# A change to a kernel

A Trainium2 kernel in Tile for eight cores. Each change is traced through the code before it is run; then its result is given, and at the end why.

## The reference

~~~python
import numpy as np
import jax
import jax.numpy as jnp
def _softmax(x, axis=-1):
    return jax.nn.softmax(x, axis=axis)
def _gelu(x):
    return jax.nn.gelu(x, approximate=True)
def _silu(x):
    return jax.nn.silu(x)
def _sigmoid(x):
    return jax.nn.sigmoid(x)
def _layernorm(x, axis=-1, eps=1e-05):
    m = jnp.mean(x, axis=axis, keepdims=True)
    v = jnp.var(x, axis=axis, keepdims=True)
    return (x - m) / jnp.sqrt(v + eps)
def _scatter_add(tgt, idx, src, axis=0):
    return tgt.at[idx].add(src)
def _segment_sum(src, seg, n):
    return jax.ops.segment_sum(src, seg, n)
kernel_name = 'mk_xattn_ffn_d1_seqx_r2_a7e938'
def setup_float32(seed: int=0):
    np.random.seed(seed)
    _w = jnp.asarray
    def _rec_inputs():
        import jax
        import jax.numpy as jnp
        _rk = jax.random.key(0)
        x = -0.0002928 + 1 * jax.random.normal(jax.random.fold_in(_rk, 1), (8, 1024, 512), jnp.float32)
        _lenS = 1024 - jax.random.randint(jax.random.fold_in(_rk, 7), (8,), 0, max(1, 1024 // 4) + 1, jnp.int32)
        _lenS2 = 64 - jax.random.randint(jax.random.fold_in(_rk, 8), (8,), 0, max(1, 64 // 4) + 1, jnp.int32)
        _ctx_1024P = jax.random.normal(jax.random.fold_in(_rk, 11), (8, 16, 512), jnp.float32)
        _ctx_1024c = jax.random.dirichlet(jax.random.fold_in(_rk, 511), 0.3 * jnp.ones((16,), jnp.float32), (8, 64))
        _ctx_1024t = jnp.einsum('bsk,bkd->bsd', _ctx_1024c, _ctx_1024P)
        _ctx_1024t = _ctx_1024t * jax.lax.rsqrt(jnp.mean(jnp.square(_ctx_1024t)) + 1e-12) * 0.953939
        ctx_1024 = 4.13588e-05 + 0.999923 * (_ctx_1024t + 0.3 * jax.random.normal(jax.random.fold_in(_rk, 611), (8, 64, 512), jnp.float32))
        return (x, ctx_1024)
    x, ctx_1024 = _rec_inputs()
    def _L0_xattn_setup():
        import jax, jax.numpy as jnp
        import numpy as np
        EMBED_DIM = 512
        NUM_HEADS = 16
        HEAD_DIM = EMBED_DIM // NUM_HEADS
        key = jax.random.key(0)
        ks = jax.random.split(key, 11)
        B, Q, K = (4, 512, 1024)
        s = 1.0 / np.sqrt(EMBED_DIM)
        return {'query': jax.random.normal(ks[0], (B, Q, EMBED_DIM), jnp.float32), 'key': jax.random.normal(ks[1], (B, K, EMBED_DIM), jnp.float32), 'value': jax.random.normal(ks[2], (B, K, EMBED_DIM), jnp.float32), 'Wq': jax.random.normal(ks[3], (EMBED_DIM, EMBED_DIM), jnp.float32) * s, 'bq': jnp.zeros((EMBED_DIM,), jnp.float32), 'Wk': jax.random.normal(ks[4], (EMBED_DIM, EMBED_DIM), jnp.float32) * s, 'bk': jnp.zeros((EMBED_DIM,), jnp.float32), 'Wv': jax.random.normal(ks[5], (EMBED_DIM, EMBED_DIM), jnp.float32) * s, 'bv': jnp.zeros((EMBED_DIM,), jnp.float32), 'Wo': jax.random.normal(ks[6], (EMBED_DIM, EMBED_DIM), jnp.float32) * s, 'bo': jnp.zeros((EMBED_DIM,), jnp.float32)}
    _L0_xattn_all = _L0_xattn_setup()
    _L0_xattn_in = {k: v for k, v in _L0_xattn_all.items() if k in ('Wq', 'bq', 'Wk', 'bk', 'Wv', 'bv', 'Wo', 'bo')}
    del _L0_xattn_all
    def _L0_ffn_setup():
        import jax, jax.numpy as jnp
        import numpy as np
        B, N, D = (4, 1024, 512)
        SPARSITY = 0.01
        key = jax.random.key(0)
        k1, k2, k3 = jax.random.split(key, 3)
        x = jax.random.normal(k1, (B, N, D), dtype=jnp.float32)
        spatial = jax.random.normal(k2, (D, D), dtype=jnp.float32) * 0.02
        freq = jnp.fft.fft(spatial, axis=-1)
        k = int(D * SPARSITY)
        mag = jnp.abs(freq)
        kth = jax.lax.top_k(mag, k)[0][:, -1:]
        w_sparse = jnp.where(mag >= kth, freq, 0.0 + 0j)
        bias = jax.random.normal(k3, (D,), dtype=jnp.float32) * 0.01
        return {'x': x, 'w_freq_real': jnp.real(w_sparse).astype(jnp.float32), 'w_freq_imag': jnp.imag(w_sparse).astype(jnp.float32), 'bias': bias}
    _L0_ffn_all = _L0_ffn_setup()
    _L0_ffn_in = {k: v for k, v in _L0_ffn_all.items() if k in ('w_freq_real', 'w_freq_imag', 'bias')}
    del _L0_ffn_all
    return {'x': x, 'ctx_1024': ctx_1024, 'L0_xattn_Wq': _L0_xattn_in['Wq'], 'L0_xattn_bq': _L0_xattn_in['bq'], 'L0_xattn_Wk': _L0_xattn_in['Wk'], 'L0_xattn_bk': _L0_xattn_in['bk'], 'L0_xattn_Wv': _L0_xattn_in['Wv'], 'L0_xattn_bv': _L0_xattn_in['bv'], 'L0_xattn_Wo': _L0_xattn_in['Wo'], 'L0_xattn_bo': _L0_xattn_in['bo'], 'L0_ffn_w_freq_real': _L0_ffn_in['w_freq_real'], 'L0_ffn_w_freq_imag': _L0_ffn_in['w_freq_imag'], 'L0_ffn_bias': _L0_ffn_in['bias']}
def reference_float32(x, ctx_1024, L0_xattn_Wq, L0_xattn_bq, L0_xattn_Wk, L0_xattn_bk, L0_xattn_Wv, L0_xattn_bv, L0_xattn_Wo, L0_xattn_bo, L0_ffn_w_freq_real, L0_ffn_w_freq_imag, L0_ffn_bias):
    import jax
    import jax.numpy as jnp
    def _L0_xattn_ref(query, key, value, Wq, bq, Wk, bk, Wv, bv, Wo, bo):
        import jax, jax.numpy as jnp
        import numpy as np
        EMBED_DIM = 512
        NUM_HEADS = 16
        HEAD_DIM = EMBED_DIM // NUM_HEADS
        B = query.shape[0]
        q = query @ Wq.T + bq
        k = key @ Wk.T + bk
        v = value @ Wv.T + bv
        q = q.reshape(B, -1, NUM_HEADS, HEAD_DIM)
        k = k.reshape(B, -1, NUM_HEADS, HEAD_DIM)
        v = v.reshape(B, -1, NUM_HEADS, HEAD_DIM)
        scores = jnp.einsum('bqhd,bkhd->bhqk', q, k) / np.sqrt(HEAD_DIM).astype(np.float32)
        probs = jax.nn.softmax(scores, axis=-1)
        out = jnp.einsum('bhqk,bkhd->bqhd', probs, v)
        out = out.reshape(B, -1, EMBED_DIM)
        return out @ Wo.T + bo
    def _L0_ffn_ref(x, w_freq_real, w_freq_imag, bias):
        import jax, jax.numpy as jnp
        import numpy as np
        B, N, D = (4, 1024, 512)
        SPARSITY = 0.01
        w = jax.lax.complex(w_freq_real, w_freq_imag)
        x_freq = jnp.fft.fft(x, axis=-1)
        y_freq = jnp.einsum('bnd,do->bno', x_freq, w)
        y = jnp.real(jnp.fft.ifft(y_freq, axis=-1))
        return y + bias
    x = x + _L0_xattn_ref(_layernorm(x, axis=-1), ctx_1024, ctx_1024, L0_xattn_Wq, L0_xattn_bq, L0_xattn_Wk, L0_xattn_bk, L0_xattn_Wv, L0_xattn_bv, L0_xattn_Wo, L0_xattn_bo)
    x = x + _L0_ffn_ref(_layernorm(x, axis=-1), L0_ffn_w_freq_real, L0_ffn_w_freq_imag, L0_ffn_bias)
    return x
_drawn_inputs = setup_float32
def setup_float32(seed=0):
    import zlib
    import numpy as np
    out = dict(_drawn_inputs(seed))
    spreads = {'L0_xattn_bq': (0.0, 0.394),
     'L0_xattn_bk': (0.0, 0.8),
     'L0_xattn_bv': (0.0, 0.1),
     'L0_xattn_bo': (0.0, 0.1)}
    factors = {'L0_ffn_bias': 8.0}
    for name, (base, spread) in spreads.items():
        noise = np.random.default_rng([zlib.crc32(name.encode()), seed]).standard_normal(out[name].shape)
        drawn = base * np.exp(spread * noise) if base else spread * noise
        out[name] = jnp.asarray(drawn.astype(out[name].dtype))
    for name, factor in factors.items():
        out[name] = (out[name] * factor).astype(out[name].dtype)
    return out
def setup_inputs():
    return {k: jnp.asarray(v).astype(jnp.bfloat16) for k, v in setup_float32(0).items()}
def reference(**inputs):
    out = reference_float32(**{k: v.astype(jnp.float32) for k, v in inputs.items()})
    return jax.tree.map(lambda v: v.astype(jnp.bfloat16), out)
~~~

## The kernel

This version passes the check below.

~~~python
import ml_dtypes
import numpy as np
from concourse import bass, mybir
from concourse.libnrt import ArmIdentity, get_fabric
BF = mybir.dt.bfloat16
F32 = mybir.dt.float32
ET = mybir.EngineType
AF = mybir.ActivationFunctionType
OP = mybir.AluOpType
D = 512
ISQ = 1.0 / float(np.sqrt(32.0))
WS = ("Wq", "Wk", "Wv", "Wo")
PE_COL = 1.0 / 1950
R_LO, R_HI = 1e-30, 1e20
XN_ENG = {"DVE": 0.33}
def input_shard_spec():
    return {"L0_xattn_" + k: (("core_a", "core_b"), "hbm") for k in WS}
def rank0_of(arm):
    base = arm.logical - arm.logical % 8
    for k in range(128):
        a = ArmIdentity(k, n=128)
        if a.logical == base:
            return a.pa
def dft_tables():
    n = np.arange(D)
    ang = 2.0 * np.pi * (np.outer(n, n) % D) / D
    c, s = np.cos(ang), np.sin(ang)
    c1, s1 = c.copy(), s.copy()
    c1[0], s1[0] = 0.0, 0.0
    f1 = np.zeros((8, 128, 4, 192))
    for r in range(8):
        rows = np.array([t * 128 + 16 * r + i for t in range(4) for i in range(16)])
        blk = np.concatenate([c1[:, rows], s1[:, rows], -c1[:, rows]], axis=1)
        f1[r] = blk.reshape(4, 128, 192).transpose(1, 0, 2)
    f2 = np.concatenate([c[:, 0:257], s[:, 1:256]], axis=1).reshape(4, 128, D).transpose(1, 0, 2) / D
    return f1.astype(ml_dtypes.bfloat16), f2.astype(ml_dtypes.bfloat16)
class Op:
    def __init__(self, name, engs, fn, deps=(), prio=0.0, ready=0.0, alloc=None, uses=()):
        self.name, self.engs, self.fn, self.prio, self.ready = name, engs, fn, prio, ready
        self.deps, self.alloc, self.uses = list(deps), alloc, list(uses)
CHUNKS = [(0, 1), (1, 1), (2, 2), (4, 1), (5, 1), (6, 1), (7, 1)]
ORDER = """
    warm0 wWk st0 wWq wWke:A wWqe:A wWv wWo warm1 wWve:D rs0 st1 wWoe:A xn0 bq bqe bW tWq tWk tWv ctx xT0 rs1 xn1
    st2 ctxe0 xT0e:A xT1 xT1e:D loads st3 ctxe1 q01 qe01:D rs2 q00 q11 q10 qe00:A k ke1 xn3 xT3 xT3e:A xn2 qe11:D
    qe10:D xT2 ke0 xb1 v s10 s00 ve1 xb2 s02 xT2e:A q20 ex00 s12 ve0 ex02 av0 nm0 q21 ex10 qe20:A s21 s20 qe21:D tWo
    ex12 ex21 ex20 xb4 av1 A0 A1 s23 aT0 aT0e:A nm1 aT1 aT1e:A A2 st4 A3 s22 tW Ae:A st5 wo1 st6 xb5 rs3 xn4 rs4
    ex23 M xT4 ex22 re1 rb1 x1T1 xn5 xb0 Me st7 xT5 xT4e:A xT5e:A wo0 rs5 x1T1e:A re0 av2 nm2 q31 qe31:D xn6 q30
    qe30:A xc0 q41 qe41:A q40 qe40:D av3 s32 ex32 xc1 aT2 rs6 aT2e:D s30 nm3 Mall ex30 f10 fi10 x1T0 s42 av4 nm4 s40
    wo2 xT6 rb0 x1T0e:D re2 ex42 aT4 aT4e:D ex40 xn7 f00 xT6e:A fi00 rb2 q50 xc2 av5 x1T2 q51 nm5 wo4 re4 xc4 qe50:A
    s50 aT5 x1T2e:A qe51:A ex50 s52 ex52 f20 fi20 xT7 aT5e:A av6 x1T4 wo5 xT7e:A x1T4e:A xb6 nm6 f40 re5 aT6 xc5 rb4
    fi40 aT6e:D rb5 q60 qe60:D aT3 q61 x1T5 x1T5e:A wo6 f50 qe61:A re6 aT3e:A x1T6 s62 xc6 ex62 xb7 fi50 s60 wo3
    ex60 rb6 x1T6e:D xb3 re3 av7 nm7 f60 fi60 x1T3 f6256 fi6256 x1T3e:A aT7 aT7e:D xc3 f30 rb3 fi30 wo7 re7 xc7 rb7
    x1T7+11 x1T7e:D f70+7 guard fi70 f7256 fi7256
"""
def kernel(tc, ins, outs):
    nc = tc.nc
    out = outs[0]
    x = ins["x"]
    ctx = ins["ctx_1024"]
    fab = get_fabric()
    f1_np, f2_np = dft_tables()
    ident_d = nc.inline_tensor(np.eye(128).astype(ml_dtypes.bfloat16), name="ident_c")
    f1_d = nc.inline_tensor(f1_np.reshape(8, 128, 768), name="f1_c")
    f2_d = nc.inline_tensor(f2_np.reshape(128, 2048), name="f2_c")
    pid = nc.partition_id([ET.SP])
    with (
        tc.sbuf_pool(name="const", bufs=1) as cp,
        tc.sbuf_pool(name="work", bufs=4) as wp,
        tc.sbuf_pool(name="slow", bufs=1) as zp,
        tc.psum_pool(name="psm", bufs=6) as psm,
        tc.psum_pool(name="psa", bufs=1) as psa,
    ):
        ident = cp.tile([128, 128], BF, name="ident")
        wn = {k: cp.tile([128, 256], BF, name=f"n{k}") for k in WS}
        ws = {k: cp.tile([128, 2, 128], BF, name=f"s{k}") for k in WS}
        ctxn = cp.tile([64, D], BF, name="ctxn")
        xp = [cp.tile([128, 1, D], BF, name=f"x{j}") for j in range(2)]
        xp += [cp.tile([128, 2, D], BF, name=f"xp{c}") for c in range(1, 4)]
        xt = [xp[0][:, 0, :], xp[1][:, 0, :]] + [xp[2 + c][:, u, :] for c in range(3) for u in range(2)]
        wr = cp.tile([128, 4, D], BF, name="wr")
        wi = cp.tile([128, 4, D], BF, name="wi")
        f1 = cp.tile([128, 4, 192], BF, name="f1")
        f2 = cp.tile([128, 4, D], BF, name="f2")
        brow = {k: cp.tile([1, D], BF, name="b" + k) for k in ("bq",)}
        bbc = {k: cp.tile([128, D], BF, name="b" + k) for k in ("bv", "bo", "fb")}
        def wload(eng, k):
            eng.dma_start(out=wn[k][:], in_=ins["L0_xattn_" + k][:, :])
        def xload(eng, i):
            n = 1 if i < 2 else 2
            j = i if i < 2 else 2 * (i - 1)
            eng.dma_start(out=xp[i][:], in_=x[bass.ds(pid, 1), j * 128:(j + n) * 128, :].rearrange("a (c p) i -> p (a c) i", p=128))
        def row(nm):
            return ins[nm][:].rearrange("(a n) -> a n", a=1)
        nc.scalar.dma_start(out=ident[:], in_=ident_d[:, :])
        wload(nc.scalar, "Wq")
        wload(nc.scalar, "Wk")
        wload(nc.gpsimd, "Wv")
        wload(nc.gpsimd, "Wo")
        for k in ("bq",):
            nc.gpsimd.dma_start(out=brow[k][:], in_=row("L0_xattn_" + k))
        xload(nc.sync, 0)
        xload(nc.sync, 1)
        nc.sync.dma_start(out=ctxn[:], in_=ctx[bass.ds(pid, 1), :, :].rearrange("a k d -> k (a d)"))
        xload(nc.sync, 2)
        def late_loads(e):
            def load(out, in_):
                d = nc.sync.dma_start(out=out, in_=in_)
                for k in WS:
                    tc.add_manual_dep(d.ins, evac[k].ins.name,
                                      mybir.DependencyInfo(mybir.DependencyClass.Sync, mybir.DependencyReason.DATA),
                                      reason="the weights go first")
            def fl(t, name):
                load(t[:], ins[name][:, :].rearrange("(c p) i -> p c i", p=128))
            def xl(i):
                j = 2 * (i - 1)
                load(xp[i][:], x[bass.ds(pid, 1), j * 128:(j + 2) * 128, :].rearrange("a (c p) i -> p (a c) i", p=128))
            load(bbc["bv"][:], row("L0_xattn_bv").to_broadcast([128, D]))
            load(f1[:].rearrange("p a b -> p (a b)"), f1_d[bass.ds(pid, 1), :, :].rearrange("a p f -> p (a f)"))
            fl(wr, "L0_ffn_w_freq_real")
            fl(wi, "L0_ffn_w_freq_imag")
            load(bbc["bo"][:], row("L0_xattn_bo").to_broadcast([128, D]))
            load(f2[:].rearrange("p a b -> p (a b)"), f2_d[:, :])
            xl(3)
            load(bbc["fb"][:], row("L0_ffn_bias").to_broadcast([128, D]))
            xl(4)
        nc.scalar.preload_act_table_set("natural_log_exp_and_others")
        eps = cp.tile([128, 1], F32, name="eps")
        nc.gpsimd.memset(eps[:], 1e-5)
        ones = cp.tile([1, 128], BF, name="ones")
        nc.gpsimd.memset(ones[:], 1.0)
        junk = cp.tile([128, D], BF, name="junk")
        warm = cp.tile([128, D], BF, name="warm")
        nc.vector.memset(warm[:], 0.0)
        kbd = cp.tile([128, 4, 2, 128], BF, name="kbd")
        nc.vector.memset(kbd[:], 0.0)
        vbd = cp.tile([128, 8, 66], BF, name="vbd")
        nc.vector.memset(vbd[:], 0.0)
        nc.vector.memset(vbd[0:64, :, 32:33], 1.0)
        nc.vector.memset(vbd[64:128, :, 65:66], 1.0)
        Mall = cp.tile([128, 4, D], BF, name="Mall")
        mine = cp.tile([64, D], BF, name="mine")
        stage = [cp.tile([128, D], BF, name=f"st{j}") for j in range(8)]
        land = cp.tile([128, 7, 8, D], BF, name="land")
        xb = [cp.tile([128, D], BF, name=f"xb{j}") for j in range(8)]
        wT = {k: cp.tile([128, 4, 2, 2, 128], BF, name="t" + k) for k in WS}
        ctxT = cp.tile([128, 4, 2, 64], BF, name="ctxT")
        bqc = cp.tile([128, 4], F32, name="bqc")
        AT = cp.tile([128, 4, 128], BF, name="AT")
        ps, sb, evac, pad = {}, {}, {}, {}
        ops = []
        def new(pool, key, shape, dt):
            if pool == "psa":
                ps[key] = psa.tile(shape, dt, name="psa_t")
                return ps[key]
            n = int(np.prod(shape[1:]))
            ap = psm.tile([128, D], F32, name="psm_t")[:]
            for _ in range(pad.get(key, 0)):
                nc.tensor.matmul(ap[:, 0:128], lhsT=warm[:, 0:128], rhs=warm[:, 0:128], start=True, stop=True)
            if dt == BF:
                ap = ap.bitcast(BF)
            ap = ap[0:shape[0], 0:n]
            if len(shape) == 3:
                ap = ap.rearrange("p (a b) -> p a b", a=shape[1])
            ps[key] = ap
            return ap
        def add(name, engs, cost, fn, deps=(), prio=0.0, ready=0.0, alloc=None, uses=()):
            if isinstance(engs, str):
                engs = {engs: cost}
            if alloc:
                alloc = (alloc, name)
                uses = [name] + list(uses)
            ops.append(Op(name, engs, fn, deps, prio, ready, alloc, uses))
        def move(e, o, i):
            return nc.vector.tensor_copy(o, i) if e == "DVE" else nc.scalar.copy(o, i)
        EVB = {"DVE": 0.34, "ACT": 0.48}
        def transpose_op(name, rows, dst, deps, prio, ready=0.0, cols=128):
            def pe(e):
                t = new("psm", name, [128, 4, cols], BF)
                for i, r in enumerate(rows()):
                    nc.tensor.transpose(t[:, i, :], r, ident[0:cols, 0:cols])
            add(name, "PE", cols * 4 * PE_COL, pe, list(deps) + (["warm1"] if name == "xT0" else []), prio, ready, alloc="psm")
            add(name + "e", EVB, 0, lambda e: move(e, dst(), ps[name][:]), [name], prio, uses=[name])
        def warm_pe(e, n=6):
            t = new("psm", "warm0", [128, D], F32) if n == 6 else ps["warm0"]
            for _ in range(n):
                nc.tensor.matmul(t, lhsT=warm[:, 0:128], rhs=warm[:], start=True, stop=True)
        add("warm0", "PE", 2.7, warm_pe, [], -20, 0.4, alloc="psm")
        add("warm1", "PE", 1.0, lambda e: warm_pe(e, 4), ["wWo", "warm0"], -20, uses=["warm0"])
        for w, k in enumerate(WS):
            def w_pe(e, k=k):
                t = new("psm", "w" + k, [128, 2, 128], BF)
                for i in range(2):
                    nc.tensor.transpose(t[:, i, :], wn[k][:, i * 128:(i + 1) * 128], ident[:])
            add("w" + k, "PE", 0.22, w_pe, ["warm0"], ready=(3.1, 3.3, 3.8, 4.4)[w], alloc="psm")
            add("w" + k + "e", {"DVE": .22, "ACT": .33}, 0,
                lambda e, k=k: evac.__setitem__(k, move(e, ws[k][:], ps["w" + k])), ["w" + k], uses=["w" + k])
        def w_bcast(e):
            with tc.collective(replica_groups=[list(range(8))], shared_outs=[wT[k][:] for k in WS], sems=4) as cc:
                incs = [cc.remote_dma_broadcast_einops(wT[k][:].rearrange("p a b t o -> p (a b) (t o)"),
                                                       ws[k][:].rearrange("p t o -> p (t o)"), remote_sem=cc.sems[n],
                                                       repeat="R p f -> S p R f") for n, k in enumerate(WS)]
                for n, k in enumerate(WS):
                    cc.wait_inc(cc.sems[n], incs[n], acquire=[wT[k][:]])
        add("bW", "POOL", 0.2, w_bcast, ["w" + k + "e" for k in WS])
        for n, k in enumerate(WS):
            add("t" + k, "DMA", 1.45 if n else 1.2, lambda e: None, ["t" + WS[n - 1] if n else "bW"])
        add("loads", "SP", 0.0, late_loads, ["w" + k + "e" for k in WS])
        add("tW", "POOL", 0.1, lambda e: None, ["tWo"])
        def ctx_pe(e):
            t = new("psm", "ctx", [128, 4, 64], BF)
            for i in range(4):
                nc.tensor.transpose(t[:, i, :], ctxn[:, i * 128:(i + 1) * 128], ident[0:64, 0:64])
        add("ctx", "PE", 0.22, ctx_pe, [], -8.4, 4.8, alloc="psm")
        add("ctxe0", {"ACT": .28}, 0, lambda e: move(e, ctxT[:, :, 0, :], ps["ctx"][:]), ["ctx"], -9, uses=["ctx"])
        add("ctxe1", {"ACT": .28}, 0, lambda e: move(e, ctxT[:, :, 1, :], ps["ctx"][:]), ["ctx"], -9, uses=["ctx"])
        def bq_pe(e):
            t = new("psm", "bq", [128, 4], F32)
            for i in range(4):
                nc.tensor.matmul(t[:, i:i + 1], lhsT=brow["bq"][:, i * 128:(i + 1) * 128], rhs=ones[:, 0:1],
                                 start=True, stop=True)
        add("bq", "PE", 0.18, bq_pe, [], -8.4, 4.8, alloc="psm")
        add("bqe", "DVE", 0.1, lambda e: nc.vector.tensor_copy(bqc[:], ps["bq"][:]), ["bq"], -9, uses=["bq"])
        def k_pe(e):
            t = new("psm", "k", [128, 4, 64], F32)
            for o in range(4):
                for i in range(4):
                    nc.tensor.matmul(t[:, o, :], lhsT=wT["Wk"][:, o, i // 2, i % 2, :], rhs=ctxT[:, i, 0, :],
                                     start=(i == 0), stop=(i == 3))
        def k_evac(hs):
            def fn(e):
                for h in hs:
                    dst = kbd[32 * h:32 * h + 32, :, h // 2, (h % 2) * 64:(h % 2) * 64 + 64]
                    src = ps["k"][32 * h:32 * h + 32, :, :]
                    if e == "ACT":
                        nc.scalar.mul(dst, src, ISQ)
                    else:
                        nc.vector.tensor_scalar(dst, src, ISQ, None, OP.mult)
            return fn
        add("k", "PE", 0.6, k_pe, ["ctxe0"] + ["tWk"], -7, alloc="psm")
        add("ke0", "DVE", 0.7, k_evac((0, 2)), ["k"], -7, uses=["k"])
        add("ke1", "ACT", 0.75, k_evac((1, 3)), ["k"], -7, uses=["k"])
        def v_pe(e):
            t = new("psm", "v", [128, D], F32)
            for i in range(4):
                nc.tensor.matmul(t[:], lhsT=ctxT[:, i, :, :].rearrange("p a k -> p (a k)"), rhs=wT["Wv"][:, :, i // 2, i % 2, :],
                                 start=(i == 0), stop=(i == 3))
        def v_evac(h):
            def half(t, p):
                return t[p].rearrange("p (u a d) -> p u a d", u=8, a=2)[:, :, h, :]
            p = slice(64 * h, 64 * h + 64)
            nc.vector.tensor_tensor(vbd[p, :, 33 * h:33 * h + 32], half(ps["v"], p), half(bbc["bv"], p), OP.add)
        add("v", "PE", 2048 * PE_COL, v_pe, ["ctxe0", "ctxe1"] + ["tWv"], 5, alloc="psm")
        for h in range(2):
            add(f"ve{h}", "DVE", 0.35, lambda e, h=h: v_evac(h), ["v"], 5, 11.5, uses=["v"])
        def spec1(k):
            def fn(e):
                if k == 0:
                    new("psm", "A0", [128, 4, 128], F32)
                for d in range(4):
                    nc.tensor.matmul(ps["A0"][:, k, :], lhsT=wr[:, d, k * 128:(k + 1) * 128], rhs=f1[:, d, 0:128],
                                     start=(d == 0), stop=False)
                for d in range(4):
                    nc.tensor.matmul(ps["A0"][:, k, :], lhsT=wi[:, d, k * 128:(k + 1) * 128], rhs=f1[:, d, 64:192],
                                     start=False, stop=(d == 3))
            return fn
        for k in range(4):
            add(f"A{k}", "PE", 1024 * PE_COL, spec1(k), [f"A{k - 1}"] if k else [], 6 + .1 * k, 15.1,
                alloc=None if k else "psm", uses=[] if not k else ["A0"])
        add("Ae", {"DVE": .6, "ACT": .48}, 0, lambda e: move(e, AT[:], ps["A0"][:]), ["A3"], 6, uses=["A0"])
        def spec2(e):
            t = new("psm", "M", [64, D], F32)
            for a, (lo, hi) in enumerate(((0, 257), (257, 512))):
                for k in range(4):
                    nc.tensor.matmul(t[:, lo:hi], lhsT=AT[:, k, a * 64:(a + 1) * 64], rhs=f2[:, k, lo:hi],
                                     start=(k == 0), stop=(k == 3))
        qs = cp.tile([64, 256], F32, name="qs")
        def spec_e(e):
            p = ps["M"]
            nc.vector.tensor_copy(qs[:, 0:255], p[:, 257:512])
            nc.vector.tensor_copy(mine[:, 0:257:256], p[:, 0:257:256])
            nc.vector.tensor_tensor(mine[:, 1:256], p[:, 1:256], qs[:, 0:255], OP.add)
            nc.vector.tensor_tensor(mine[:, 511:256:-1], p[:, 1:256], qs[:, 0:255], OP.subtract)
        def bcast(e):
            with tc.collective(replica_groups=[list(range(8))], shared_outs=[Mall[:]], sems=1) as cc:
                inc = cc.remote_dma_broadcast_einops(Mall[:], mine[:], remote_sem=cc.sems[0],
                                                     repeat="R (t i) c -> S (R i) t c",
                                                     sizes={"t": 4, "i": 16})
                cc.wait_inc(cc.sems[0], inc, acquire=[Mall[:]])
        add("M", "PE", 2048 * PE_COL, spec2, ["Ae"], 6, 16.9, alloc="psm")
        add("Me", "DVE", 1.12, spec_e, ["M"], 6, uses=["M"])
        add("Mall", "POOL", 3.2, bcast, ["Me"], 6)
        XREADY = (3.5, 4.3, 5.5, 5.5, 17.6, 17.6, 19.0, 19.0)
        T = 4.7
        CH = list(CHUNKS)
        chunk_of = {j0 + u: (c, u) for c, (j0, n) in enumerate(CH) for u in range(n)}
        def st1(e, c, u, j):
            st = wp.tile([128, 6], F32, name="st")
            nc.vector.bn_stats(st[:], xt[j])
            nc.vector.bn_aggr(sb["mv", c][:, u, :], st[:])
        def rs1(e, c, lo, hi):
            rs = sb["rs", c][:, lo:hi, :]
            nc.scalar.activation(rs, sb["mv", c][:, lo:hi, 1:2], AF.Ln, bias=eps[:])
            nc.scalar.activation(rs, rs, AF.Exp, scale=-0.5)
        def xn(e, c, u, j):
            sb["xn", j] = wp.tile([128, D], BF, name="xn")
            eng = nc.vector if e == "DVE" else nc.gpsimd
            eng.tensor_scalar(sb["xn", j][:], xt[j], sb["mv", c][:, u, 0:1], sb["rs", c][:, u, :],
                              OP.subtract, OP.mult)
        def xb_f(e, j):
            nc.gpsimd.tensor_tensor(xb[j][:], xt[j], bbc["bo"][:], OP.add)
        def q_pe(e, c, n, h):
            t = new("psm", f"q{c}{h}", [128, 2, n], F32)
            for a in range(2):
                o = 2 * h + a
                for i in range(4):
                    nc.tensor.matmul(t[:, a, :], lhsT=wT["Wq"][:, o, i // 2, i % 2, :],
                                     rhs=sb["xT", c][:, i, :], start=(i == 0), stop=(i == 3))
        def q_ev(e, c, n, h):
            t, d = ps[f"q{c}{h}"], sb["qT", c][:, 2 * h:2 * h + 2, :]
            if e == "DVE":
                nc.vector.tensor_tensor(d, t, bqc[:, 2 * h:2 * h + 2].unsqueeze(2).to_broadcast([128, 2, n]), OP.add)
            else:
                for a in range(2):
                    nc.scalar.activation(d[:, a, :], t[:, a, :], AF.Identity, bias=bqc[:, 2 * h + a:2 * h + a + 1])
        def s_pe(e, c, n, o, w):
            t = new("psm", f"s{c}{o}", [128, 2 * w, n], F32)
            for a in range(2 * w):
                nc.tensor.matmul(t[:, a, :], lhsT=kbd[:, o + a // 2, a % 2, :], rhs=sb["qT", c][:, o + a // 2, :],
                                 start=True, stop=True)
        def s_ex(e, c, o, w):
            nc.scalar.activation(sb["ex", c][:, 2 * o:2 * o + 2 * w, :], ps[f"s{c}{o}"], AF.Exp)
        for c, (j0, nt) in enumerate(CH):
            b, n = j0 * T, nt * 128
            bl, bq_ = (-7, -7.6) if c == 0 else (b, b)
            sb["mv", c] = cp.tile([128, nt, 2], F32, name=f"mv{c}")
            sb["rs", c] = cp.tile([128, nt, 1], F32, name=f"rs{c}")
            sb["xT", c] = cp.tile([128, 4, n], BF, name=f"xT{c}")
            sb["qT", c] = cp.tile([128, 4, n], BF, name=f"qT{c}")
            sb["ex", c] = cp.tile([128, 8, n], BF, name=f"ex{c}")
            for u in range(nt):
                j = j0 + u
                add(f"st{j}", "DVE", 0.8, lambda e, c=c, u=u, j=j: st1(e, c, u, j), ["xn1"] if j > 1 else [], bl - 3, XREADY[j])
                add(f"xn{j}", XN_ENG, 0, lambda e, c=c, u=u, j=j: xn(e, c, u, j), [f"rs{c}"], bl - 2.5)
                add(f"xb{j}", "POOL", 1.35, lambda e, j=j: xb_f(e, j), [], b + 8, max(XREADY[j], 15.6))
                transpose_op(f"xT{j}",
                             lambda j=j: [sb["xn", j][:, i * 128:(i + 1) * 128] for i in range(4)],
                             lambda c=c, u=u: sb["xT", c][:, :, u * 128:u * 128 + 128], [f"xn{j}"], bl - 1.5)
            add(f"rs{c}", "ACT", 0.43, lambda e, c=c, nt=nt: rs1(e, c, 0, nt), [f"st{j0 + u}" for u in range(nt)])
            for h in range(2):
                add(f"q{c}{h}", "PE", 8 * n * PE_COL, lambda e, c=c, n=n, h=h: q_pe(e, c, n, h),
                    [f"xT{j0 + u}e" for u in range(nt)] + ["tWq"], bq_ + h, alloc="psm")
                add(f"qe{c}{h}", {"DVE": .06 + .27 * nt, "ACT": .4 + .16 * nt}, 0,
                    lambda e, c=c, n=n, h=h: q_ev(e, c, n, h), [f"q{c}{h}", "bqe"], bq_ + h, uses=[f"q{c}{h}"])
            w = 2 // nt
            for o in range(0, 4, w):
                add(f"s{c}{o}", "PE", 2 * w * n * PE_COL, lambda e, c=c, n=n, o=o, w=w: s_pe(e, c, n, o, w),
                    [f"qe{c}{o // 2}", "ke0", "ke1"], b + 1 + o * .5, alloc="psm")
                add(f"ex{c}{o}", "ACT", 0.48, lambda e, c=c, o=o, w=w: s_ex(e, c, o, w),
                    [f"s{c}{o}"], b + 1 + o * .5, uses=[f"s{c}{o}"])
        def av(e, j):
            t = new("psa", f"av{j}", [128, 2, 512], F32)
            c, o = chunk_of[j][0], chunk_of[j][1] * 128
            for u in range(8):
                nc.tensor.matmul(t[:, u // 4, (u % 4) * 66:(u % 4) * 66 + 66], lhsT=sb["ex", c][:, u, o:o + 128],
                                 rhs=vbd[:, u, :], start=True, stop=True)
        rcs = cp.tile([128, 8, 2, 8], F32, name="rcs")
        okl = cp.tile([128, 128], F32, name="okl")
        okh = cp.tile([128, 128], F32, name="okh")
        nok = cp.tile([128, 1], F32, name="nok")
        bad = cp.tile([128, 1], F32, name="bad")
        landb = cp.tile([128, 7], F32, name="landb")
        badb = cp.tile([128, 8], BF, name="badb")
        nc.gpsimd.memset(landb[:], 0.0)
        def norm(e, j):
            pv = ps[f"av{j}"][:, :, 0:264].rearrange("p a (h e) -> p a h e", e=33)
            rc = rcs[:, j, :, :].unsqueeze(3)
            nc.vector.reciprocal(rc, pv[:, :, :, 32:33])
            at = sb["at", j] = wp.tile([128, D], BF, name="at")
            nc.vector.tensor_tensor(at[:].rearrange("p (a h e) -> p a h e", a=2, h=8), pv[:, :, :, 0:32],
                                    rc.to_broadcast([128, 2, 8, 32]), OP.mult)
        def wo(e, j):
            t = new("psm", f"wo{j}", [128, D], F32)
            for i in range(4):
                nc.tensor.matmul(t[:], lhsT=sb["aT", j][:, i, :], rhs=wT["Wo"][:, :, i // 2, i % 2, :], start=(i == 0), stop=(i == 3))
        def resid(e, j):
            sb["x1", j] = wp.tile([128, D], BF, name="x1")
            sm = sb["sm", j] = wp.tile([128, 1], F32, name="sm")
            nc.vector.scalar_tensor_tensor(sb["x1", j][:], ps[f"wo{j}"][:], 1.0, xb[j][:], OP.mult, OP.add, accum_out=sm[:])
        def x1b(e, j):
            sb["x1b", j] = wp.tile([128, D], BF, name="x1b")
            nc.vector.tensor_tensor(sb["x1b", j][:], sb["x1", j][:], bbc["fb"][:], OP.add)
        def rs2(e, j):
            rs = sb["rs2", j] = wp.tile([128, 1], F32, name="rs2")
            em = wp.tile([128, 1], F32, name="em")
            sq = wp.tile([128, 1], F32, name="sq")
            nc.scalar.activation(em[:], sb["sm", j][:], AF.Square, scale=1.0 / D)
            nc.scalar.activation(em[:], em[:], AF.Identity, scale=-1.0, bias=eps[:])
            nc.scalar.activation(junk[:], sb["x1", j][:], AF.Square, accum_out=sq[:])
            nc.scalar.activation(rs[:], sq[:], AF.Ln, scale=1.0 / D, bias=em[:])
            nc.scalar.activation(rs[:], rs[:], AF.Exp, scale=-0.5)
        def tr_dst(nm, j):
            sb[nm, j] = wp.tile([128, 4, 128], BF, name=nm)
            return sb[nm, j][:]
        def parts(j):
            return [(0, 512)] if j < 6 else [(0, 256), (256, 512)]
        def ffn(e, j, lo, hi):
            t = new("psm", f"f{j}{lo}", [128, D], F32)
            for i in range(4):
                nc.tensor.matmul(t[:, lo:hi], lhsT=sb["x1T", j][:, i, :], rhs=Mall[:, i, lo:hi], start=(i == 0), stop=(i == 3))
        def final(e, j, lo, hi):
            nc.vector.scalar_tensor_tensor(stage[j][:, lo:hi], ps[f"f{j}{lo}"][:, lo:hi], sb["rs2", j][:],
                                           sb["x1b", j][:, lo:hi], OP.mult, OP.add)
        for j in range(8):
            b, c = j * T + 4, chunk_of[j][0]
            add(f"av{j}", "PE", 528 * PE_COL, lambda e, j=j: av(e, j), ["ve0", "ve1"] + [f"ex{c}{o}" for o in range(0, 4, 2 // CH[c][1])],
                b, alloc="psa")
            add(f"nm{j}", "DVE", 0.89, lambda e, j=j: norm(e, j), [f"av{j}"], b, uses=[f"av{j}"])
            transpose_op(f"aT{j}", lambda j=j: [sb["at", j][:, i * 128:(i + 1) * 128] for i in range(4)],
                         lambda j=j: tr_dst("aT", j), [f"nm{j}"], b + 1)
            add(f"wo{j}", "PE", 2048 * PE_COL, lambda e, j=j: wo(e, j), [f"aT{j}e"] + ["tWo"],
                b + 2, alloc="psm")
            add(f"re{j}", "DVE", 0.62, lambda e, j=j: resid(e, j), [f"wo{j}", f"xb{j}"], b + 2, uses=[f"wo{j}"])
            add(f"rb{j}", "ACT", 1.25, lambda e, j=j: rs2(e, j), [f"re{j}"], b + 3)
            add(f"xc{j}", "DVE", 0.34, lambda e, j=j: x1b(e, j), [f"re{j}"], b + 3.5)
            transpose_op(f"x1T{j}", lambda j=j: [sb["x1", j][:, i * 128:(i + 1) * 128] for i in range(4)],
                         lambda j=j: tr_dst("x1T", j), [f"re{j}"], b + 3)
            for lo, hi in parts(j):
                add(f"f{j}{lo}", "PE", 4 * (hi - lo) * PE_COL, lambda e, j=j, lo=lo, hi=hi: ffn(e, j, lo, hi),
                    [f"x1T{j}e", "Mall"], b + 4, alloc="psm")
                add(f"fi{j}{lo}", "DVE", 0.1 + 0.56 * (hi - lo) / 512, lambda e, j=j, lo=lo, hi=hi: final(e, j, lo, hi),
                    [f"f{j}{lo}", f"rb{j}", f"xc{j}"], b + 4, uses=[f"f{j}{lo}"])
        def guard(e):
            rv = rcs[:].rearrange("p j a h -> p (j a h)")
            nc.vector.tensor_scalar(okl[:], rv, R_LO, None, OP.is_ge)
            nc.vector.scalar_tensor_tensor(okh[:], rv, R_HI, okl[:], OP.is_le, OP.mult)
            nc.vector.tensor_reduce(nok[:], okh[:], mybir.AxisListType.X, OP.add)
            nc.vector.tensor_scalar(bad[:], nok[:], -1.0, 128.0, OP.mult, OP.add)
            nc.vector.tensor_copy(badb[:, 7:8], bad[:])
        add("guard", "DVE", 1.2, guard, [f"nm{j}" for j in range(8)], 7 * T + 7.2)
        steps = {o.name: o for o in ops}
        done = set()
        with tc.manual_schedule(engines={ET.PE, ET.DVE, ET.Activation, ET.Pool}):
            for tok in ORDER.split():
                n, _, k = tok.partition("+")
                n, _, e = n.partition(":")
                pad[n] = int(k or 0)
                o = steps[n]
                assert done.issuperset(o.deps), n
                o.fn({"D": "DVE", "A": "ACT", "": next(iter(o.engs))}[e])
                done.add(n)
        assert len(done) == len(ops)
        last = [n.partition("+")[0] for n in ORDER.split() if n[:2] == "fi" or n == "guard"]
        pieces = [(int(n[2]), int(n[3:]), hi) for n in last if n != "guard" for lo, hi in parts(int(n[2])) if lo == int(n[3:])]
        flag_at = min(last.index("guard") + 1, len(pieces))
        with tc.collective(replica_groups=[list(range(8))], shared_outs=[land[:], landb[:]], sems=len(pieces) + 1) as cc:
            sems = cc.sems
            for arm in tc.SwitchCoreId(engines=[ET.Pool], n=128):
                r = arm.logical % 8
                d = rank0_of(arm)
                if r != 0:
                    m = fab.get_dma_mask(arm.pa.rid, int(arm.pa.se_id), d.rid, int(d.se_id))
                    for n, (j, lo, hi) in enumerate(pieces + [(None, 0, 0)]):
                        if n == flag_at:
                            cc.remote_dma(landb[:, r - 1:r], bad[:], remote_sem=sems[-1],
                                          pid=d.pnc, routing_id=d.rid, dma_engine_mask=m)
                        if j is None:
                            break
                        cc.remote_dma(land[:, r - 1, j, lo:hi], stage[j][:, lo:hi], remote_sem=sems[n],
                                      pid=d.pnc, routing_id=d.rid, dma_engine_mask=m)
                else:
                    cc.wait_entry_barrier(synchronizes=[land[:], landb[:]])
                    for n, (j, lo, hi) in enumerate(pieces + [(None, 0, 0)]):
                        if n == flag_at:
                            cc.wait_inc(sems[-1], 80, acquire=[landb[:]])
                        if j is None:
                            break
                        cc.wait_inc(sems[n], 80, acquire=[land[:, :, j, lo:hi]])
        for arm in tc.SwitchCoreId(engines=[ET.SP], n=128):
            if arm.logical % 8 == 0:
                for j, lo, hi in pieces:
                    nc.sync.dma_start(out=out[0, j * 128:(j + 1) * 128, lo:hi], in_=stage[j][:, lo:hi])
                    nc.sync.dma_start(out=out[1:8, j * 128:(j + 1) * 128, lo:hi].rearrange("b p d -> p b d"),
                                      in_=land[:, :, j, lo:hi])
        onec = cp.tile([128, 1], BF, name="onec")
        nc.gpsimd.memset(onec[:], 1.0)
        nc.vector.tensor_copy(badb[:, 0:7], landb[:])
        pf = psm.tile([128, D], F32, name="psm_t")
        nc.tensor.matmul(pf[0:1, 0:8], lhsT=onec[:], rhs=badb[:], start=True, stop=True)
        cnt = cp.tile([1, 1], F32, name="cnt")
        flag = cp.tile([1, 1], mybir.dt.int32, name="flag")
        nc.vector.tensor_reduce(cnt[:], pf[0:1, 0:8], mybir.AxisListType.X, OP.add)
        nc.vector.tensor_scalar(flag[:], cnt[:], 0.0, None, OP.is_gt)
        unsafe = nc.values_load(flag[0:1, 0:1], engines=[ET.SP, ET.PE, ET.DVE, ET.Activation, ET.Pool], min_val=0, max_val=1)
        with tc.If(unsafe > 0):
            with tc.For_i(0, 8, 1) as bi:
                nc.sync.dma_start(out=ctxn[:], in_=ctx[bass.ds(bi, 1), :, :].rearrange("a k d -> k (a d)"))
                ctx_pe("")
                for a in range(2):
                    nc.vector.tensor_copy(ctxT[:, :, a, :], ps["ctx"])
                k_pe("")
                k_evac((0, 1, 2, 3))("DVE")
                v_pe("")
                v_evac(0)
                v_evac(1)
                with tc.For_i(0, 1024, 128) as ti:
                    xz = xp[0][:, 0, :]
                    nc.sync.dma_start(out=xz, in_=x[bass.ds(bi, 1), bass.ds(ti, 128), :].rearrange("a p i -> p (a i)"))
                    xt[0] = xz
                    CH[0] = (0, 1)
                    for k in ("xT", "qT", "ex"):
                        sb[k, 0] = sb[k, 6]
                    st1("DVE", 0, 0, 0)
                    st1("DVE", 0, 0, 0)
                    rs1("ACT", 0, 0, 1)
                    xn("DVE", 0, 0, 0)
                    xb_f("POOL", 0)
                    def flip(dst, src):
                        t = new("psm", "flip", [128, 4, 128], BF)
                        for i in range(4):
                            nc.tensor.transpose(t[:, i, :], src[:, i * 128:(i + 1) * 128], ident[:])
                        nc.vector.tensor_copy(dst, t)
                    flip(sb["xT", 0][:], sb["xn", 0][:])
                    for h in range(2):
                        q_pe("", 0, 128, h)
                        q_ev("ACT", 0, 128, h)
                    sc = psa.tile([128, 2, 512], F32, name="psa_t")
                    for o in range(4):
                        nc.tensor.matmul(sc[:, o // 2, (o % 2) * 256:(o % 2) * 256 + 256], lhsT=sb["qT", 0][:, o, :],
                                         rhs=kbd[:, o, :, :].rearrange("p a k -> p (a k)"), start=True, stop=True)
                    mx = zp.tile([128, 16], F32, name="mx")
                    sh = wr[:].rearrange("p a b -> p (a b)").bitcast(F32).rearrange("p (h k) -> p h k", k=64)
                    pz = wi[:].rearrange("p a b -> p (a b)")[:, 0:1024]
                    sv = sc[:].rearrange("p a (h k) -> p (a h) k", k=64)
                    nc.vector.tensor_reduce(mx[:], sv, mybir.AxisListType.X, OP.max)
                    nc.vector.tensor_tensor(sh, sv, mx[:].unsqueeze(2).to_broadcast([128, 16, 64]), OP.subtract)
                    nc.scalar.activation(pz, sh.rearrange("p h k -> p (h k)"), AF.Exp)
                    for g in range(2):
                        flip(sb["ex", 0][:, 4 * g:4 * g + 4, :], pz[:, g * 512:(g + 1) * 512])
                    av("", 0)
                    norm("", 0)
                    sb["aT", 0] = wp.tile([128, 4, 128], BF, name="aT")
                    flip(sb["aT", 0][:], sb["at", 0][:])
                    wo("", 0)
                    resid("", 0)
                    rs2("", 0)
                    x1b("", 0)
                    sb["x1T", 0] = wp.tile([128, 4, 128], BF, name="x1T")
                    flip(sb["x1T", 0][:], sb["x1", 0][:])
                    ffn("", 0, 0, 512)
                    oz = stage[0] = xp[1][:, 0, :]
                    final("", 0, 0, 512)
                    nc.sync.dma_start(out=out[bass.ds(bi, 1), bass.ds(ti, 128), :].rearrange("a p i -> p (a i)"), in_=oz)
~~~

## The check

Each version is built for the chip and then run in the instruction-level simulator with its race detector on. The run must end, and the outputs must be finite and agree with the reference within bounds. A version can fail by a data race, a semaphore race, a deadlock, NaN or inf, wrong values, a read of memory that it has not written, or a refusal by the build. The simulator fills memory that was never written with NaN and refuses most reads of bytes that still belong to an earlier tile. Tile gives a tile its slot at its first write; tiles of one tag take their slots in the order in which the code first writes them, while other ready work may be reordered; a deadlock over slots is found when the kernel is built.

## Change 1, to the kernel above

~~~diff
--- before.py
+++ after.py
@@ -25,13 +25,11 @@
     n = np.arange(D)
     ang = 2.0 * np.pi * (np.outer(n, n) % D) / D
     c, s = np.cos(ang), np.sin(ang)
-    c1, s1 = c.copy(), s.copy()
-    c1[0], s1[0] = 0.0, 0.0
-    f1 = np.zeros((8, 128, 4, 192))
+    f1 = np.zeros((8, 128, 2, 256))
     for r in range(8):
         rows = np.array([t * 128 + 16 * r + i for t in range(4) for i in range(16)])
-        blk = np.concatenate([c1[:, rows], s1[:, rows], -c1[:, rows]], axis=1)
-        f1[r] = blk.reshape(4, 128, 192).transpose(1, 0, 2)
+        blk = [m[0:256, rows[par::2]] for par in range(2) for m in (c, -s, s, c)]
+        f1[r] = np.concatenate(blk, axis=1).reshape(2, 128, 256).transpose(1, 0, 2)
     f2 = np.concatenate([c[:, 0:257], s[:, 1:256]], axis=1).reshape(4, 128, D).transpose(1, 0, 2) / D
     return f1.astype(ml_dtypes.bfloat16), f2.astype(ml_dtypes.bfloat16)
 class Op:
@@ -40,17 +38,17 @@
         self.deps, self.alloc, self.uses = list(deps), alloc, list(uses)
 CHUNKS = [(0, 1), (1, 1), (2, 2), (4, 1), (5, 1), (6, 1), (7, 1)]
 ORDER = """
-    warm0 wWk st0 wWq wWke:A wWqe:A wWv wWo warm1 wWve:D rs0 st1 wWoe:A xn0 bq bqe bW tWq tWk tWv ctx xT0 rs1 xn1
-    st2 ctxe0 xT0e:A xT1 xT1e:D loads st3 ctxe1 q01 qe01:D rs2 q00 q11 q10 qe00:A k ke1 xn3 xT3 xT3e:A xn2 qe11:D
-    qe10:D xT2 ke0 xb1 v s10 s00 ve1 xb2 s02 xT2e:A q20 ex00 s12 ve0 ex02 av0 nm0 q21 ex10 qe20:A s21 s20 qe21:D tWo
-    ex12 ex21 ex20 xb4 av1 A0 A1 s23 aT0 aT0e:A nm1 aT1 aT1e:A A2 st4 A3 s22 tW Ae:A st5 wo1 st6 xb5 rs3 xn4 rs4
-    ex23 M xT4 ex22 re1 rb1 x1T1 xn5 xb0 Me st7 xT5 xT4e:A xT5e:A wo0 rs5 x1T1e:A re0 av2 nm2 q31 qe31:D xn6 q30
-    qe30:A xc0 q41 qe41:A q40 qe40:D av3 s32 ex32 xc1 aT2 rs6 aT2e:D s30 nm3 Mall ex30 f10 fi10 x1T0 s42 av4 nm4 s40
-    wo2 xT6 rb0 x1T0e:D re2 ex42 aT4 aT4e:D ex40 xn7 f00 xT6e:A fi00 rb2 q50 xc2 av5 x1T2 q51 nm5 wo4 re4 xc4 qe50:A
-    s50 aT5 x1T2e:A qe51:A ex50 s52 ex52 f20 fi20 xT7 aT5e:A av6 x1T4 wo5 xT7e:A x1T4e:A xb6 nm6 f40 re5 aT6 xc5 rb4
-    fi40 aT6e:D rb5 q60 qe60:D aT3 q61 x1T5 x1T5e:A wo6 f50 qe61:A re6 aT3e:A x1T6 s62 xc6 ex62 xb7 fi50 s60 wo3
-    ex60 rb6 x1T6e:D xb3 re3 av7 nm7 f60 fi60 x1T3 f6256 fi6256 x1T3e:A aT7 aT7e:D xc3 f30 rb3 fi30 wo7 re7 xc7 rb7
-    x1T7+11 x1T7e:D f70+7 guard fi70 f7256 fi7256
+    warm0 wWq wWk st0 wWqe:A wWv st1 wWve:A wWo rs0 warm1 wWoe:A wWke:D rs1 xn0 bW loads bq st3 xT0 tWq ctx xT0e:A
+    xn1 ctxe1 bqe st2 xT1 ctxe0 tWk q00 xT1e:D q01 rs2 q10 qe00:A tWv xn3 q11 qe01:D qe10:A xn2 xT3 qe11:D k xT3e:D
+    tWo xT2 ke1 ke0 v xT2e:A s00 tW ve1 s12 ex00 s02 ve0 q21 ex12 ex02 s10 A5:D qe21:A av0 q20 nm0 ex10 s22 A6:D
+    A4:G qe20:A av1 aT0 A7:D s23 ex22 s20 xb1 nm1 s21 ex23 A0 aT0e:A A1 A2 ex20 aT1 xb0 st4 A3 ex21 wo0 aT1e:A Ae:D
+    rs3 xb5 st6 av3 wo1 xn4 rs5 nm3 xb6 xT4 M xT4e:A re1 xb7 re0 q30 rb1 aT3 Me x1T0 q31 xb3 qe30:A av2 xc0 x1T1
+    aT3e:A xn6 s30 x1T0e:D x1T1e:A xT6 Mall xc1 wo3 ex30 xT6e:D nm2 qe31:A q51 rb0 re3 s32 q50 qe51:D x1T3 ex32 st7
+    aT2 x1T3e:A s52 xb2 f10 aT2e:D rb3 qe50:D st5 wo2 xb4 ex52 fi10 rs4 s50 xc3 rs6 f30 re2 ex50 xn7 rb2 x1T2 xn5
+    xT7 fi30 f00 xc2 x1T2e:A av6 xT7e:A fi00 f20 nm6 q61 fi20 q60 qe61:A aT6 qe60:D av4 aT6e:A xT5 nm4 s60 xT5e:A
+    s62 wo6 ex60 ex62 q41 re6 aT4 q40 xc6 aT4e:A qe41:D av7 rb6 qe40:D x1T6 nm7 wo4 x1T6e:A s42 re4 s40 ex42 f60 xc4
+    ex40 x1T4 fi60 f6256 rb4 x1T4e:D av5 fi6256 aT7 f40 nm5 aT7e:D aT5 fi40 wo7 aT5e:A guard wo5 re7 re5 x1T7 rb7
+    x1T7e:D x1T5 xc7 f7256 xc5 x1T5e:A f70 fi7256 rb5 f50 fi70 fi50
 """
 def kernel(tc, ins, outs):
     nc = tc.nc
@@ -60,7 +58,7 @@
     fab = get_fabric()
     f1_np, f2_np = dft_tables()
     ident_d = nc.inline_tensor(np.eye(128).astype(ml_dtypes.bfloat16), name="ident_c")
-    f1_d = nc.inline_tensor(f1_np.reshape(8, 128, 768), name="f1_c")
+    f1_d = nc.inline_tensor(f1_np.reshape(8, 128, 512), name="f1_c")
     f2_d = nc.inline_tensor(f2_np.reshape(128, 2048), name="f2_c")
     pid = nc.partition_id([ET.SP])
     with (
@@ -79,7 +77,8 @@
         xt = [xp[0][:, 0, :], xp[1][:, 0, :]] + [xp[2 + c][:, u, :] for c in range(3) for u in range(2)]
         wr = cp.tile([128, 4, D], BF, name="wr")
         wi = cp.tile([128, 4, D], BF, name="wi")
-        f1 = cp.tile([128, 4, 192], BF, name="f1")
+        f1 = cp.tile([128, 2, 256], BF, name="f1")
+        wf = cp.tile([128, 4, 2, D], BF, name="wf")
         f2 = cp.tile([128, 4, D], BF, name="f2")
         brow = {k: cp.tile([1, D], BF, name="b" + k) for k in ("bq",)}
         bbc = {k: cp.tile([128, D], BF, name="b" + k) for k in ("bv", "bo", "fb")}
@@ -109,15 +108,15 @@
                     tc.add_manual_dep(d.ins, evac[k].ins.name,
                                       mybir.DependencyInfo(mybir.DependencyClass.Sync, mybir.DependencyReason.DATA),
                                       reason="the weights go first")
-            def fl(t, name):
-                load(t[:], ins[name][:, :].rearrange("(c p) i -> p c i", p=128))
             def xl(i):
                 j = 2 * (i - 1)
                 load(xp[i][:], x[bass.ds(pid, 1), j * 128:(j + 2) * 128, :].rearrange("a (c p) i -> p (a c) i", p=128))
             load(bbc["bv"][:], row("L0_xattn_bv").to_broadcast([128, D]))
             load(f1[:].rearrange("p a b -> p (a b)"), f1_d[bass.ds(pid, 1), :, :].rearrange("a p f -> p (a f)"))
-            fl(wr, "L0_ffn_w_freq_real")
-            fl(wi, "L0_ffn_w_freq_imag")
+            for t, k in ((wr, "real"), (wi, "imag")):
+                w = ins["L0_ffn_w_freq_" + k]
+                load(t[1:128, 0, :], w[1:128, :])
+                load(t[:, 1:4, :], w[128:512, :].rearrange("(c p) i -> p c i", p=128))
             load(bbc["bo"][:], row("L0_xattn_bo").to_broadcast([128, D]))
             load(f2[:].rearrange("p a b -> p (a b)"), f2_d[:, :])
             xl(3)
@@ -128,6 +127,8 @@
         nc.gpsimd.memset(eps[:], 1e-5)
         ones = cp.tile([1, 128], BF, name="ones")
         nc.gpsimd.memset(ones[:], 1.0)
+        for t in (wr, wi):
+            nc.gpsimd.memset(t[0:1, 0, :], 0.0)
         junk = cp.tile([128, D], BF, name="junk")
         warm = cp.tile([128, D], BF, name="warm")
         nc.vector.memset(warm[:], 0.0)
@@ -251,20 +252,29 @@
             nc.vector.tensor_tensor(vbd[p, :, 33 * h:33 * h + 32], half(ps["v"], p), half(bbc["bv"], p), OP.add)
         add("v", "PE", 2048 * PE_COL, v_pe, ["ctxe0", "ctxe1"] + ["tWv"], 5, alloc="psm")
         for h in range(2):
-            add(f"ve{h}", "DVE", 0.35, lambda e, h=h: v_evac(h), ["v"], 5, 11.5, uses=["v"])
+            add(f"ve{h}", "DVE", 0.35, lambda e, h=h: v_evac(h), ["v", "loads"], 5, 11.5, uses=["v"])
+        def fold(n):
+            def fn(e):
+                t = (wr, wi)[n // 2]
+                eng = nc.vector if e == "DVE" else nc.gpsimd
+                eng.tensor_tensor(wf[:, n, :, :], t[:, 0:2, :], t[:, 2:4, :], (OP.add, OP.subtract)[n % 2])
+            return fn
         def spec1(k):
             def fn(e):
                 if k == 0:
                     new("psm", "A0", [128, 4, 128], F32)
-                for d in range(4):
-                    nc.tensor.matmul(ps["A0"][:, k, :], lhsT=wr[:, d, k * 128:(k + 1) * 128], rhs=f1[:, d, 0:128],
-                                     start=(d == 0), stop=False)
-                for d in range(4):
-                    nc.tensor.matmul(ps["A0"][:, k, :], lhsT=wi[:, d, k * 128:(k + 1) * 128], rhs=f1[:, d, 64:192],
-                                     start=False, stop=(d == 3))
+                for par in range(2):
+                    dst = ps["A0"][:, k, :].rearrange("p (a m q) -> p a m q", a=2, q=2)[:, :, :, par]
+                    for n in range(2):
+                        for d in range(2):
+                            nc.tensor.matmul(dst, lhsT=wf[:, 2 * n + par, d, k * 128:(k + 1) * 128],
+                                             rhs=f1[:, d, (2 * par + n) * 64:(2 * par + n + 1) * 64],
+                                             start=(n + d == 0), stop=(n + d == 2))
             return fn
+        for n in range(4):
+            add(f"A{n + 4}", {"DVE": 0.62, "POOL": 2.6}, 0, fold(n), ["loads"], 6, (13.6, 13.6, 15.1, 15.1)[n])
         for k in range(4):
-            add(f"A{k}", "PE", 1024 * PE_COL, spec1(k), [f"A{k - 1}"] if k else [], 6 + .1 * k, 15.1,
+            add(f"A{k}", "PE", 512 * PE_COL, spec1(k), [f"A{k - 1}"] if k else [f"A{n}" for n in range(4, 8)], 6 + .1 * k, 15.1,
                 alloc=None if k else "psm", uses=[] if not k else ["A0"])
         add("Ae", {"DVE": .6, "ACT": .48}, 0, lambda e: move(e, AT[:], ps["A0"][:]), ["A3"], 6, uses=["A0"])
         def spec2(e):
@@ -286,7 +296,7 @@
                                                      repeat="R (t i) c -> S (R i) t c",
                                                      sizes={"t": 4, "i": 16})
                 cc.wait_inc(cc.sems[0], inc, acquire=[Mall[:]])
-        add("M", "PE", 2048 * PE_COL, spec2, ["Ae"], 6, 16.9, alloc="psm")
+        add("M", "PE", 2048 * PE_COL, spec2, ["Ae", "loads"], 6, 16.9, alloc="psm")
         add("Me", "DVE", 1.12, spec_e, ["M"], 6, uses=["M"])
         add("Mall", "POOL", 3.2, bcast, ["Me"], 6)
         XREADY = (3.5, 4.3, 5.5, 5.5, 17.6, 17.6, 19.0, 19.0)
@@ -339,9 +349,9 @@
             sb["ex", c] = cp.tile([128, 8, n], BF, name=f"ex{c}")
             for u in range(nt):
                 j = j0 + u
-                add(f"st{j}", "DVE", 0.8, lambda e, c=c, u=u, j=j: st1(e, c, u, j), ["xn1"] if j > 1 else [], bl - 3, XREADY[j])
+                add(f"st{j}", "DVE", 0.8, lambda e, c=c, u=u, j=j: st1(e, c, u, j), ["loads"] if j > 3 else [], bl - 3, XREADY[j])
                 add(f"xn{j}", XN_ENG, 0, lambda e, c=c, u=u, j=j: xn(e, c, u, j), [f"rs{c}"], bl - 2.5)
-                add(f"xb{j}", "POOL", 1.35, lambda e, j=j: xb_f(e, j), [], b + 8, max(XREADY[j], 15.6))
+                add(f"xb{j}", "POOL", 1.35, lambda e, j=j: xb_f(e, j), ["loads"], b + 8, max(XREADY[j], 15.6))
                 transpose_op(f"xT{j}",
                              lambda j=j: [sb["xn", j][:, i * 128:(i + 1) * 128] for i in range(4)],
                              lambda c=c, u=u: sb["xT", c][:, :, u * 128:u * 128 + 128], [f"xn{j}"], bl - 1.5)
@@ -421,7 +431,7 @@
                 b + 2, alloc="psm")
             add(f"re{j}", "DVE", 0.62, lambda e, j=j: resid(e, j), [f"wo{j}", f"xb{j}"], b + 2, uses=[f"wo{j}"])
             add(f"rb{j}", "ACT", 1.25, lambda e, j=j: rs2(e, j), [f"re{j}"], b + 3)
-            add(f"xc{j}", "DVE", 0.34, lambda e, j=j: x1b(e, j), [f"re{j}"], b + 3.5)
+            add(f"xc{j}", "DVE", 0.34, lambda e, j=j: x1b(e, j), [f"re{j}", "loads"], b + 3.5)
             transpose_op(f"x1T{j}", lambda j=j: [sb["x1", j][:, i * 128:(i + 1) * 128] for i in range(4)],
                          lambda j=j: tr_dst("x1T", j), [f"re{j}"], b + 3)
             for lo, hi in parts(j):
@@ -446,7 +456,7 @@
                 pad[n] = int(k or 0)
                 o = steps[n]
                 assert done.issuperset(o.deps), n
-                o.fn({"D": "DVE", "A": "ACT", "": next(iter(o.engs))}[e])
+                o.fn({"D": "DVE", "A": "ACT", "G": "POOL", "": next(iter(o.engs))}[e])
                 done.add(n)
         assert len(done) == len(ops)
         last = [n.partition("+")[0] for n in ORDER.split() if n[:2] == "fi" or n == "guard"]
~~~

### Trace

1. The diff, hunk by hunk.
- `dft_tables`: `f1` becomes [8,128,2,256], blocks (c, -s, s, c) per parity, rows 0:256; the zeroing of row 0 leaves the tables.
- `ORDER`: rewritten; adds A4..A7, pads dropped; touches psm (6 slots), psa (1), wp tags (4).
- `f1_d` [8,128,512]; `f1` [128,2,256]; new `wf` [128,4,2,512].
- Loads: `wr`/`wi` split into `t[1:128, 0, :]` and `t[:, 1:4, :]`.
- New `memset(t[0:1, 0, :], 0.0)` on GpSimd.
- `fold`: A4..A7 write `wf`; `spec1` writes stride-2 columns of `ps["A0"]`.
- Deps of ve, M, st, xb, xc altered; engine key "G".

2. Writers before readers. `wr[0,0,:]` comes from the memset, partitions 1..127 of chunk 0 from `w[1:128, :]`, chunks 1..3 from `w[128:512, :]`. Every byte has one writer. The Trainium skill, DMA: Bandwidth & Descriptors, lists a 127-partition transfer as running on one engine: slow but legal, 127 descriptors. "loads" is traced before A5, st4, xb1 and ve1. A5, A6, A4, A7 write `wf[:,1]`, `wf[:,2]`, `wf[:,0]`, `wf[:,3]` before A0. A4 on GpSimd has SBUF operands only. `wf` adds 8 KiB and `f1` loses 512 B; `land` (56 KiB) is the largest tile and the total stays far below 208 KiB.

3. Slots. psm from warm0: warm0, wWq, wWk, wWv, wWo, bq fill six. The next six, xT0, ctx, xT1, q00, q01 and q10, find slots: warm1, wWqe, wWke, wWve and wWoe are traced before xT0, and bqe before q10. Middle: A0 lives until Ae with aT0, aT1, wo0 and s21 beside it, at most five. psa: av0 nm0, av1 nm1, av3 nm3, av2 nm2, av6 nm6, av4 nm4, av7 nm7, av5 nm5; each nm precedes the next av. Tag x1T: writes 0,1,3 then f10; 2 after f30; never more than three live. Tag x1: re1, re0, re3, then re2 after xc1; four slots suffice. No slot cycle shows in these samples.

4. Signs and indices of the fold. The old column a*64+m held wr·c + wi·s (a=0) and wr·s − wi·c (a=1). With `rows[m] = t*128+16r+i`, the parity of the row is the parity of m, and c[d+256,n] = (−1)^n c[d,n], so even m uses the sum (`wf[:,0]`, `wf[:,2]`) and odd m the difference (`wf[:,1]`, `wf[:,3]`); `2 * n + par` selects exactly that. `f1` columns per parity are 128 wide: c, −s, s, c of 32 each; `(2*par+n)*64` gives [c|−s] for n=0 and [s|c] for n=1. So a=0 is wr·c + wi·s, unchanged, and a=1 is −wr·s + wi·c, the negative of the old value. `dst` column is a*64 + 2m' + par, the old layout.

5. Does the flipped sign survive `spec_e`? `spec2` and `spec_e` are unchanged: `mine[:, 1:256]` = P + Q, `mine[:, 511:256:-1]` = P − Q, with P = A0·c/D and Q = A1·s/D. The reference is M[n,t] = Re(Σ F[n,d] W[d,o] e^{+iθot})/D, F = c − i·s. F·W has real part c·wr + s·wi = A0 and imaginary part B = c·wi − s·wr. Then M = A0·cos − B·sin. The old A1 = s·wr − c·wi = −B, so M = P + Q for t in 1..255, as coded. Recheck of the old slices: `blk` = [c, s, −c], 64 each; `f1[:, d, 0:128]` = [c|s] with wr; `f1[:, d, 64:192]` = [s|−c] with wi. That confirms old A1 = −B. New A1 = +B, so `mine[:, t]` = P − Q_old, which is the correct value of column 512−t. The columns of `Mall` come out mirrored: the FFN term for column t lands at 512−t.

6. Size of that error. Each row of W has about 10 nonzero entries (top 5 with conjugate pairs tied, 5 or 6 in fact) of magnitude near 0.02·√512·2.3 ≈ 1. x_freq has magnitude √512; y_freq sums about 5–6 such terms per column, so √(512·5.5); the inverse FFT divides by √512 in effect and the real part keeps up to half the power, so y has a spread near 1.7 or more. Is y symmetric under t → 512−t? w[d,512−o] = conj w[d,o], so y_freq[512−o] = Σ x_f[d]·conj w[d,o], not equal to y_freq[o]. But Re ifft takes the Hermitian part: (y_f[o] + conj y_f[−o])/2 = Σ w[d,o]·Re x_f[d]. In matrix terms, the symmetric parts matter: A0[n,−o] = c·wr − s·wi and B[n,−o] = −c·wi − s·wr, so P keeps c·wr and Q_old keeps −c·wi, the part odd in o. wi is as large as wr and c·wi does not vanish, so Q has the size of P. The mirrored result is off by 2Q, of order 1 on outputs of order 2.

7. PSUM written-bits in `spec1`, k=0. par=0: (n,d) = (0,0) has `start=True`, clears the bank's bits and writes even columns 0..126; (0,1), (1,0), (1,1) add. par=1: (0,0) clears again, writes odd columns; the even data stay. The Trainium skill, PSUM — Partial Sum Buffer, says a first matmul clears bits, not data, that a strided output sets bits only on its columns, and that matmuls complete in program order. The groups are sequential, so k=1..3 behave alike. `n + d == 2` holds only for (1,1). The fp32 stride of 2 elements is aligned; `dst` holds 2×32 = 64 columns against 64 of `rhs`. Ae follows A3. The lines by which the builder accepts a 3-D strided matmul output are not printed.

8. Remaining places. Zeroing row 0 of W equals zeroing table row 0, and with the fold row 256 enters through partition 0 of `t[:, 2:4, :]` times c[0,n]·(−1)^n = c[256,n]; s[256,n] is 0 either way. st3 and st2 lose the "xn1" dep; they read `xp[2]`, loaded by `xload(nc.sync, 2)` up front. st3 precedes st2, both before rs2. `pieces` is formed from the new order: fi10, fi30, fi00, fi20, fi60, fi6256, fi40, guard, fi7256, fi70, fi50; ten pieces, `flag_at` = 8, all columns covered. The late reuse of `wr`/`wi` in the `If` block follows the folds. `bW` now precedes "loads"; both follow the four evacuations in the trace.

9. Weighing. No unwritten read, slot cycle or illegal operand shows in the printed lines. The sign of the a=1 half is flipped in `dft_tables` while `spec_e` keeps add for 1..255 and subtract for the mirror; this holds on every schedule and gives finite values. A build refusal of the strided PSUM output or a slot cycle outside the sampled stretches is possible but not shown. The forecast is finite, wrong outputs.

Verdict before the run: it gives wrong values (chance of passing: 4 in 100).

### Result

The version gave wrong values.

~~~text
AssertionError: relative error 1.170385e+00 > 2e-2
assert 1.1703846697387505 < 0.02
~~~

## Trying a fix

Steps 4 and 5 found it: `(c, -s, s, c)` negates the a=1 half while `spec_e` keeps its signs, hence 1.170385e+00 against 2e-2. A repair must restore that half's sign; the table line does it for both parities at once, leaving the fold intact.

~~~diff
--- before.py
+++ after.py
@@ -29,5 +29,5 @@
     for r in range(8):
         rows = np.array([t * 128 + 16 * r + i for t in range(4) for i in range(16)])
-        blk = [m[0:256, rows[par::2]] for par in range(2) for m in (c, -s, s, c)]
+        blk = [m[0:256, rows[par::2]] for par in range(2) for m in (c, s, s, -c)]
         f1[r] = np.concatenate(blk, axis=1).reshape(2, 128, 256).transpose(1, 0, 2)
     f2 = np.concatenate([c[:, 0:257], s[:, 1:256]], axis=1).reshape(4, 128, D).transpose(1, 0, 2) / D
~~~

With `n=0` reading [c|s] and `n=1` reading [s|-c], the a=1 half is wr·s − wi·c again, which the add and subtract of `spec_e` expect. Shapes, order, slots and space stay as they were. The extra bf16 rounding of `wf` should be small against 2e-2. A second fault could still be hidden, but the traced order shows none. Chance of passing: 92 in 100.

The patched version passed the check.

The run confirms that the sign of the a=1 half was the whole of the failure; the patched version was not run on a chip. The patch cures the fault and adds no order. It gives up nothing: the fold, the smaller `f1`, the new `ORDER` and the moved zeroing all stay. The try says that a repair must restore that half's sign, which is too strict: exchanging `OP.add` and `OP.subtract` in `spec_e`, or negating the sine columns of `f2`, would also make the columns right. No run tried either.

## Why change 1 failed

The rule comes from the code: `spec_e` writes P + Q to `mine[:, 1:256]` and P − Q to `mine[:, 511:256:-1]`, which is the real part of the inverse transform only when the a=1 half of each block of `ps["A0"]` holds the negated imaginary part, since `f2` carries the sines with a plain sign. Before the change the plain s block, met by `wr`, and the −c block, met by `wi` through the slice `64:192`, supplied that sign. The table is a constant that the code builds, so a chip would compute the same mirrored columns.

The trace in hindsight. Steps 4 and 5 decided it. Step 3 leaves s20 out of its list of tiles beside A0, but its bound of five stands. Step 2 is wrong that the SBUF total stays "far below 208 KiB": the printed tiles add up to about 197 KiB per partition, which fits with a small margin. Step 8 says `bW` "now" precedes "loads"; it already did in the earlier `ORDER`. Step 6 first puts "about 10 nonzero entries" in each row and then corrects itself: `k = int(D * SPARSITY)` is 5, so a tied pair makes it 5 or 6. Its size of the error is a rough estimate; the formula behind the reported ratio is not printed. Step 7 left open whether the builder accepts the strided output; the patched version, with the same `spec1` and `ORDER`, settles the strided PSUM output and the slots for the build and simulator only.

To carry over. When a constant table is regrouped or folded, write out each product half with its sign from the slices the matmuls take, and compare it with what the unchanged add and subtract lines downstream assume.
